# A change to a kernel

A Trainium2 kernel in raw Bass. Each change is traced through the code before it is run; then its result is given, and at the end why.

## The inputs

From the reference program:

~~~python
kernel_name = 'mk_macaron_d1_jaxref_r8_80d7d2'
~~~

The reference program's inputs, by name, type and shape:

~~~text
L0_attn_x: float32 [8, 1024, 128]
L0_attn_Wq: float32 [128, 128]
L0_attn_bq: float32 [128]
L0_attn_Wk: float32 [128, 128]
L0_attn_bk: float32 [128]
L0_attn_Wv: float32 [128, 128]
L0_attn_bv: float32 [128]
L0_attn_Wp: float32 [128, 128]
L0_attn_bp: float32 [128]
L0_ffn_gate_w: float32 [128, 16]
L0_ffn_gate_b: float32 [16]
L0_ffn_w1: float32 [16, 128, 176]
L0_ffn_b1: float32 [16, 176]
L0_ffn_w3: float32 [16, 128, 176]
L0_ffn_b3: float32 [16, 176]
L0_ffn_w2: float32 [16, 176, 128]
L0_ffn_b2: float32 [16, 128]
L0_ffn_sw1: float32 [128, 352]
L0_ffn_sb1: float32 [352]
L0_ffn_sw3: float32 [128, 352]
L0_ffn_sb3: float32 [352]
L0_ffn_sw2: float32 [352, 128]
L0_ffn_sb2: float32 [128]
~~~

## The kernel

This version passes the check below. Parts that the changes do not touch are left out, as marked.

~~~python
from contextlib import ExitStack, contextmanager
import concourse.bass as bass
from concourse import mybir
F32 = mybir.dt.float32
F32R = mybir.dt.float32r
BF16 = mybir.dt.bfloat16
I32 = mybir.dt.int32
U32 = mybir.dt.uint32
ACT = mybir.ActivationFunctionType
ALU = mybir.AluOpType
AX = mybir.AxisListType.X
ds = bass.ds
P = 128
D = 128
HEAD_DIM = 8
E = 16
# ... lines 17 to 19 left out
GROUPS = 8
GT = 8
TILES = GROUPS * GT
TOKENS = TILES * P
K_TOP = 2
SLOT_TILES = TOKENS * K_TOP // P + E
PAIRS = SLOT_TILES // 2
ROW = D + 2
CHUNK = 4
CHUNKS = TILES // CHUNK
FEAT = [(0, 128), (128, 128), (256, 96)]
A0 = 96
# ... lines 32 to 38 stand in the diff
    sems = []
    def sem(name):
        sems.append(nc.alloc_semaphore(name=name))
        return sems[-1]
    yield sem
    nc.clear_and_free_semaphores(sems)
    nc.all_engine_barrier()
def wait(eng, sem, value):
    if not (isinstance(value, int) and value <= 0):
        eng.wait_ge(sem, value)
def build(nc, x, wq, bq, wk, bk, wv, bv, wp, bp, gate_w, gate_b, w1, b1, w3, b3, w2, b2,
          sw1, sb1, sw3, sb3, sw2, sb2, out, xs_dram, ys_dram, resid, x3):
    top = ExitStack()
    with top:
        def sb(name, shape, dt=F32, ctx=top):
            return ctx.enter_context(nc.sbuf_tensor(name, shape, dt))
        def ps(name, shape, ctx, dt=F32):
            return ctx.enter_context(nc.psum_tensor(name, shape, dt))
        def sem(name):
            return top.enter_context(nc.semaphore(name))
# ... lines 59 to 70 left out
        k.gw, k.gb = sb("gw_s", [P, E]), sb("gb_s", [P, E])
        k.ident = sb("ident", [P, P])
        k.onesr = sb("onesr", [33, P], F32R)
# ... lines 74 to 85 stand in the diff
        out_v = out.rearrange("b (p i) d -> p b i d", i=GT)
        resid_v = resid.rearrange("b (p i) d -> p b i d", i=GT)
# ... lines 88 to 90 left out
        for n, src in enumerate((x_v, x3_v)):
            with ExitStack() as ctx:
                xrow = sb(f"xrow{n}", [P, TILES, ROW], ctx=ctx)
# ... lines 94 to 121 stand in the diff
            (raws2[0:97, 2], k.sw2hl[0:97, 2, 0:D], k.sw2hl[0:97, 2, D:2 * D]),
# ... lines 123 to 140 left out
        with nc.Block() as block:
            @block.sync
            def _(sp):
# ... lines 144 to 149 stand in the diff
                pool.memset(k.tri[:], 1.0)
                pool.memset(k.blockdiag[:], 1.0)
# ... lines 152 to 158 stand in the diff
                pool.affine_select(out=k.tri[:], in_=k.tri[:], compare_op=ALU.is_ge, fill=0.0,
                                   base=-1, pattern=[[1, P]], channel_multiplier=-1)
                heads = k.blockdiag[:].rearrange("p (a c) -> p a c", c=HEAD_DIM)
                pool.affine_select(out=heads, in_=heads, compare_op=ALU.is_ge, fill=0.0, base=0,
                                   pattern=[[-HEAD_DIM, D // HEAD_DIM], [0, HEAD_DIM]],
                                   channel_multiplier=1).then_inc(base, 1)
                pool.wait_ge(base, 2)
                pool.affine_select(out=heads, in_=heads, compare_op=ALU.is_ge, fill=0.0,
                                   base=HEAD_DIM - 1,
                                   pattern=[[HEAD_DIM, D // HEAD_DIM], [0, HEAD_DIM]],
# ... lines 169 to 178 stand in the diff
                dve.memset(k.onesr[:].bitcast(F32), 1.0)
                for m, (raw, h, l) in enumerate(halves):
# ... lines 181 to 186 left out
            def _(act):
                for dst, src in smalls:
                    act.dma_start(dst, src).then_inc(small, 16)
                act.wait_ge(loaded, 16 * len(loads))
                for raw, h, _l in halves:
# ... lines 192 to 198 stand in the diff
        st = sb(f"a{n}_st", [P, GT, 6], ctx=ctx)
        mv, ve = sb(f"a{n}_mv", [P, GT, 2], ctx=ctx), sb(f"a{n}_ve", [P, GT], ctx=ctx)
        rs = [sb(f"a{n}_rs{r}", [P, GT], ctx=ctx) for r in range(2)]
        nm = [sb(f"a{n}_nm{r}", [P, GT], ctx=ctx) for r in range(2)]
        lgt, dev, ex = (sb(f"a{n}_{m}", [P, GT, E], ctx=ctx) for m in ("lgt", "dev", "ex"))
        m8, i8 = sb(f"a{n}_m8", [P, GT, 8], ctx=ctx), sb(f"a{n}_i8", [P, GT, 8], U32, ctx)
# ... lines 205 to 210 stand in the diff
            raw2 = [sb(f"raw2{r}", [A0 + 1, 2, 2, D], ctx=ctx) for r in range(2)]
            rawb = [sb(f"rawb{r}", [33, 2, UP], ctx=ctx) for r in range(2)]
        in_ready = [sem(f"a{n}_in{r}") for r in range(2)]
        kept = [sem(f"a{n}_kept{r}") for r in range(2)]
# ... lines 215 to 223 stand in the diff
                step(g, g)
# ... lines 225 to 231 stand in the diff
        def wslices(r, g):
            es = ds(2 * g, 2)
            w13h, w13l = (w[:, ds(2 * g * UP, 2 * UP)] for w in (k.w13h, k.w13l))
            out = [(raw13[r][:].rearrange("p e n -> p (e n)"), w13h, w13l)]
            for c, rows in ((0, A0 + 1), (1, A0)):
                out.append((raw2[r][0:rows, c], k.w2hl[0:rows, c, es, 0:D],
                            k.w2hl[0:rows, c, es, D:2 * D]))
            return out
        with nc.Block() as block:
            @block.sync
# ... lines 242 to 248 stand in the diff
                        (raw13[r][:, :, INTER:UP], w3[es].rearrange("e d n -> d e n")),
# ... lines 250 to 261 left out
                def step(s, g):
                    if s < 0:
                        if weights:
                            sp.wait_ge(zeroed, 1)
                            load_weights(0, 0)
                            load_weights(1, 1)
                    elif s < 8:
                        sp.wait_ge(xh_ready, g + 1)
                        sp.dma_start(xrow[:, ds(g * GT, GT), 0:D], xh[s % 2][:]
# ... lines 271 to 278 stand in the diff
            @block.vector
            def _(dve):
                if weights:
                    for r in range(2):
# ... lines 283 to 288 stand in the diff
                        dve.wait_ge(in_ready[r], turn(s + 1, g if isinstance(g, int) else g + 1,
                                                      r))
                        dve.sem_inc(passed, 1)
# ... lines 292 to 296 left out
                        dve.sem_inc(passed, 1)
                        for t in range(GT):
                            last = dve.bn_aggr(mv[:, t], st[:, t])
                        last.then_inc(aggr, 1)
# ... lines 301 to 307 stand in the diff
                            lgt[:], pl[(s - 1) % 2][:, 0:GT * E].rearrange("p (t e) -> p t e",
                                                                           e=E),
                            k.gb[:].unsqueeze(1).to_broadcast([P, GT, E]), ALU.add
                            ).then_inc(lg_ready, 1)
                        dve.wait_ge(lg_ready, g)
                        dve.sem_inc(passed, 1)
# ... lines 314 to 317 left out
                        dve.sem_inc(passed, 1)
                        for t in range(GT):
                            last = dve.max_index(i8[:, t], m8[:, t], lgt[:, t])
                        last.then_inc(found, 1)
                        wait(dve, ex_ready, g - 1)
                        dve.tensor_tensor(dev[:], lgt[:],
                                          m8[:, :, 0:1].to_broadcast([P, GT, E]), ALU.subtract
                                          ).then_inc(dev_ready, 1)
                        dve.tensor_tensor(r_.second[:, h], m8[:, :, 1], m8[:, :, 0],
                                          ALU.subtract)
                        dve.wait_ge(found, g)
                        dve.tensor_copy(idx[:], i8[:, :, 0:2]).then_inc(idx_ready, 1)
                    if s < 7:
                        dve.wait_ge(rstd, g + 2)
# ... lines 332 to 338 stand in the diff
                        for q, oh in enumerate(r_.onehot):
                            last = dve.tensor_tensor(
                                oh[:, h], iota, idx[:, :, q:q + 1].to_broadcast([P, GT, E]),
                                ALU.is_equal)
# ... lines 343 to 372 stand in the diff
                    act.dma_start(xrow[:, ds(g * GT, GT), 0:D],
                                  src[:, ds(g, 1)].rearrange("p b i d -> p (b i) d")
                                  ).then_inc(in_ready[s % 2], 16)
                load(0, 0)
                load(1, 1)
                def step(s, g):
                    if 0 <= s < 6:
                        load(s + 2, g + 2)
                    if 0 <= s < 8:
# ... lines 382 to 388 stand in the diff
                    if s < 7:
# ... lines 390 to 392 left out
                        if s >= 1:
                            act.wait_ge(kept[r], turn(s + 1, g if isinstance(g, int) else g + 1,
                                                      r) - 16)
                        act.sem_inc(passed, 1)
# ... lines 397 to 412 left out
            def _(pe):
                def step(s, g):
                    if 0 <= s < 8:
                        r = s % 2
                        pe.wait_ge(xt_ready, g + 1)
                        wait(pe, lg_ready, g - 1)
                        for t in range(GT):
                            last = pe.matmul(pl[r][:, t * E:(t + 1) * E],
# ... lines 421 to 426 stand in the diff
                        wait(pe, xt_ready, g)
                        for t in range(GT):
                            last = pe.transpose(pt[r][:, t * P:(t + 1) * P], xh[r][:, t],
# ... lines 430 to 454 stand in the diff
        ah, al = (t(s, [P, 3, 512], F32R) for s in ("ah", "al"))
# ... lines 456 to 467 stand in the diff
        in_ready = [sem(f"s{n}_in{r}") for r in range(2)]
        rx_ready = [sem(f"s{n}_rx{r}") for r in range(2)]
        stored = [sem(f"s{n}_st{r}") for r in range(2)]
        def steps(eng, step, first=-1, after=1):
            for c in range(first, 2):
                step(c, c)
            with eng.Fori(0, 6) as i:
                step(2, 2 * i + 2)
                step(3, 2 * i + 3)
            for c in range(14, CHUNKS + after):
                step(c, c)
# ... lines 479 to 486 left out
        with nc.Block() as block:
            @block.sync
            def _(sp):
# ... lines 490 to 492 left out
                def step(c, cv):
                    r = c % 2
                    if c < CHUNKS - 1:
                        wait(sp, xpose, cv)
                        load_x(c + 1, cv + 1)
                    if c < CHUNKS:
                        wait(sp, outr, cv - 1)
                        sp.dma_start(rx[r][:], chunk_of(src, c, cv)).then_inc(rx_ready[r], 16)
                    if c >= 2:
                        wait(sp, outr, cv - 1)
# ... lines 503 to 536 stand in the diff
            def _(dve):
                links = [0]
                def link(ins):
# ... lines 540 to 576 stand in the diff
                    for f in range(3):
                        m, mv = 3 * c + f, 3 * cv + f
                        if 0 <= c < CHUNKS:
# ... lines 580 to 583 left out
                            dve.scalar_tensor_tensor(
                                act_f[m % 2][0:w], p_hg[(2 * m + 1) % 3][0:w], k.sb13[0:w, 1, f:f + 1],
                                sil[m % 2][0:w], ALU.add, ALU.mult).then_inc(aa, 1)
# ... lines 587 to 597 left out
                        if f == 1 and c >= 1:
# ... lines 599 to 601 left out
                            dve.wait_ge(rx_ready[r], turn(c - 1, cv if isinstance(cv, int)
                                                          else cv - 1, r))
                            if c >= 3:
                                dve.wait_ge(stored[r], turn(c - 1, cv if isinstance(cv, int)
                                                            else cv - 1, r) - 16)
                            dve.scalar_tensor_tensor(rx[r][:], z[:, :, 0:D], 0.5, rx[r][:],
                                                     ALU.mult, ALU.add).then_inc(outh, 1)
                            dve.wait_ge(outh, cv)
# ... lines 610 to 627 stand in the diff
                        if 0 <= c < CHUNKS:
# ... lines 629 to 646 left out
            def _(pe):
                def step(c, cv):
                    for f in range(3):
# ... lines 650 to 675 left out
                        if 2 <= m <= 3 * CHUNKS + 1:
# ... lines 677 to 681 left out
                            for q in range(CHUNK):
                                tok = slice(q * P, (q + 1) * P)
                                z, o = p_z[(m - 2) // 3 % 2][:, q // 2], (q % 2) * 2 * D
                                pe.matmul(z[:, o:o + 2 * D], ah[0:w, g, tok], k.sw2hl[0:w, g],
                                          start=g == 0 and q % 2 == 0, stop=False,
                                          skip_group_check=True)
                                last = pe.matmul(z[:, o:o + D], al[0:w, g, tok],
# ... lines 689 to 706 stand in the diff
        y = [sb(f"e{n}_y{r}", [P, 2, D], ctx=ctx) for r in range(RING)]
# ... lines 708 to 717 left out
        names = ("xpose", "xhi", "xlo", "up", "silu", "aa", "apose", "ahi", "alo", "down", "yhi",
                 "yy", "passed")
        (xpose, xhi, xlo, up, silu, aa, apose, ahi, alo, down, yhi, yy, passed) = (
# ... lines 721 to 727 stand in the diff
                step(j, j)
            with eng.Fori(0, LOOPED) as i:
                for u in range(RING):
                    step(3 + u, RING * i + (3 + u))
            for j in range(3 + RING * LOOPED, last):
                step(j, j)
# ... lines 734 to 751 stand in the diff
                    for r in range(RING):
                        pool.wait_ge(yy, RING * i + (r + 1))
                        pool.sem_inc(passed, 1)
                        for t in range(2):
                            pool.indirect_dma_start(
                                ys, bass.IndirectOffsetOnAxis(
                                    xin[r][:, t, D:D + 1].bitcast(I32), 0),
                                y[r][:, t, :], None).then_inc(sent[r], 16)
                for r in range(RING):
                    pool.wait_ge(sent[r], 32 * (PAIRS // RING))
# ... lines 762 to 821 left out
            def _(pe):
                expert = {}
                def load_experts(first, pairs):
                    expert.clear()
                    _, got = nc.values_load_multi_w_load_instructions(
                        k.tile_expert[0:1, ds(2 * first, 2 * len(pairs))],
                        engines=[mybir.EngineType.PE], min_val=0, max_val=E - 1,
                        skip_runtime_bounds_check_because="a count of 16 compares, at most 15")
                    for q, j in enumerate(pairs):
                        expert[j] = got[2 * q:2 * q + 2]
# ... lines 832 to 839 stand in the diff
                            last = pe.transpose(p_x[:, t * P:(t + 1) * P], xin[s][:, t, 0:D],
                                                k.ident[:])
                        last.then_inc(xpose, 1)
                    if 0 <= j < PAIRS:
                        r = j % 2
                        pe.wait_ge(xlo, jv + 1)
                        wait(pe, aa, jv - 1)
# ... lines 847 to 899 left out
        rs, nm = t2("rs", [P, GT]), t2("nm", [P, GT])
        st, mv = sb("t_st", [P, GT, 6], ctx=ctx), sb("t_mv", [P, GT, 2], ctx=ctx)
        ve = sb("t_ve", [P, GT], ctx=ctx)
# ... lines 903 to 914 left out
        def steps(eng, step):
            for g in (-2, -1, 0, 1):
                step(g, g)
            with eng.Fori(0, 2) as i:
                step(2, 2 * i + 2)
                step(3, 2 * i + 3)
            for g in (6, 7, 8):
                step(g, g)
# ... lines 923 to 932 left out
                def load(g, gv):
                    sp.dma_start(tiles(gv), group(resid, gv)).then_inc(in_ready[g % 2], 16)
                    sp.dma_start(yt[g % 2][:], group(ys, gv)).then_inc(in_ready[g % 2], 16)
# ... lines 936 to 938 left out
                def step(g, gv):
                    if g < 6:
                        wait(sp, s["x2r"], gv + 1)
                        load(g + 2, gv + 2)
                    if g >= 2:
                        store(gv - 2)
# ... lines 945 to 949 left out
                def step(g, gv):
                    r = g % 2
                    if g < 6:
                        turns = 32 * ((g + 2) // 2 + 1) if isinstance(gv, int) else (
                            16 * (gv + 2 - r) + 32)
                        pool.wait_ge(in_ready[r], turns)
                        pool.tensor_tensor(yt[r][:, :, 0:D], yt[r][:, :, 0:D],
                                           yt[r][:, :, D:2 * D], ALU.add).then_inc(s["ysum"], 1)
                    if g >= 1:
                        pool.wait_ge(s["eqr"], gv)
                        pool.tensor_tensor(phq[:], phq[:], rq[:], ALU.add).then_inc(s["phqr"], 1)
                    if g < 6:
                        pool.wait_ge(s["var"], gv + 3)
                        wait(pool, s["xhr"], gv + 1)
                        pool.tensor_tensor(rs[r][:], ve[:], k.nhalf[:], ALU.pow
                                           ).then_inc(s["rstds"], 1)
# ... lines 966 to 994 left out
                        dve.sem_inc(s["passed"], 1)
# ... lines 996 to 1004 left out
                        dve.sem_inc(s["passed"], 1)
# ... lines 1006 to 1123 left out
        rs = [sb(f"c_rs{r}", [P, GT, D], ctx=ctx) for r in range(GROUPS)]
# ... lines 1125 to 1153 left out
def kernel(**inputs):
# ... lines 1155 to 1159 left out
    for name in INS:
        a = np.ascontiguousarray(inputs["L0_" + name])
        arrays["in_" + name] = a
        args.append(nc.dram_tensor("in_" + name, a.shape, mybir.dt.from_np(a.dtype),
# ... lines 1164 to 1170 stand in the diff
    build(nc, *args, xs, ys, resid, x3)
    r = run_bass_kernel_spmd(nc, [arrays], core_ids=[0])
    return r.results[0]["out"]
~~~

## The check

Each version is built for the chip and then run in the instruction-level simulator with its race detector on. The run must end, and the outputs must be finite and agree with the reference within bounds. A version can fail by a data race, a semaphore race, a deadlock, NaN or inf, wrong values, a read of memory that it has not written, or a refusal by the build. The simulator fills memory that was never written with NaN and refuses most reads of bytes that still belong to an earlier tile.

## Change 1, to the kernel above

~~~diff
--- before.py
+++ after.py
@@ -32,7 +32,10 @@
 A1 = INTER - A0
 EPS = 1e-5
 RING = 8
-PADS = 2 * RING
+REGION = TOKENS + P
+RTILES = REGION // P
+PADS = 2 * E
+XS_ROWS = E * REGION + PADS * P
 MAGIC = float(3 << 22)
 @contextmanager
 def phase(nc):
@@ -74,12 +77,12 @@
         k.tri, k.onesb = sb("tri", [P, P], BF16), sb("onesb", [P, P], BF16)
         k.blockdiag = sb("blockdiag", [P, P])
         k.iota_e, k.ones_e = sb("iota_e", [P, E]), sb("ones_e", [P, E])
-        k.iota_j = sb("iota_j", [1, SLOT_TILES])
+        k.iota_j = sb("iota_j", [P, 2])
+        k.region = sb("region", [P, E])
         k.nhalf = sb("nhalf", [P, GT])
         k.tile_expert = sb("tile_expert", [1, SLOT_TILES], I32)
-        k.pads = sb("pads", [P, PADS, ROW])
-        k.s_fill = [sem("fill0"), sem("fill1")]
-        k.xs = xs_dram
+        k.tile_at = sb("tile_at", [1, SLOT_TILES], I32)
+        k.pad_at = sb("pad_at", [1, E], I32)
         setup(nc, k, sb, ps, xs_dram, wq, bq, wk, bk, wv, bv, wp, bp, gate_w, gate_b,
               sw1, sb1, sw3, sb3, sw2, sb2)
         x_v = x.rearrange("b (p i) d -> p b i d", i=GT)
@@ -94,28 +97,27 @@
                 r_ = W()
                 r_.onehot = [sb(f"onehot{n}{q}", [P, TILES, E], BF16, ctx) for q in range(K_TOP)]
                 r_.mask = sb(f"mask{n}", [P, TILES, E], BF16, ctx)
-                r_.ssum, r_.second = (sb(f"{m}{n}", [P, TILES], ctx=ctx)
-                                      for m in ("ssum", "second"))
-                norm_and_gate(nc, k, sb, ps, n, src, xrow, r_,
+                r_.rec, r_.second = (sb(f"{m}{n}", [P, TILES], ctx=ctx)
+                                     for m in ("rec", "second"))
+                r_.slot = [sb(f"slot{n}{q}", [P, TILES], I32, ctx) for q in range(K_TOP)]
+                r_.base = [sb(f"base{n}{q}", [P, E], ctx=ctx) for q in range(2)]
+                norm_and_gate(nc, k, sb, ps, n, src, xrow, r_, xs_dram,
                               (w1, b1, w3, b3, w2, b2) if n == 0 else None)
-                route_and_share(nc, k, sb, ps, n, src, xrow, r_, xs_dram[n], resid_v)
-            experts(nc, k, sb, ps, n, xs_dram[n], ys_dram)
+                share(nc, k, sb, ps, n, src, xrow, r_, xs_dram, resid_v)
+            experts(nc, k, sb, ps, n, xs_dram, ys_dram)
             if n == 0:
                 attention(nc, k, sb, ps, resid_v, ys_v, x3_v)
         combine(nc, k, sb, resid_v, ys_v, out_v)
-FILLS = SLOT_TILES // PADS
-def fill(eng, k, xs, n, a):
-    rows = xs.rearrange("(a j p) c -> p a j c", j=PADS, p=P)
-    eng.dma_start(rows[:, ds(a, 1)].rearrange("p a j c -> p (a j) c"), k.pads[:]
-                  ).then_inc(k.s_fill[n], 16)
 def setup(nc, k, sb, ps, xs_dram, wq, bq, wk, bk, wv, bv, wp, bp, gate_w, gate_b,
           sw1, sb1, sw3, sb3, sw2, sb2):
     with phase(nc) as sem, ExitStack() as ctx:
         raws13 = sb("raws13", [P, 2 * SH], ctx=ctx)
         raws2 = sb("raws2", [P, 3, D], ctx=ctx)
+        pads = sb("pads", [P, PADS, ROW], ctx=ctx)
         rawa = sb("rawa", [33, 6 * D], ctx=ctx)
         zeroed, loaded, small = sem("su_zeroed"), sem("su_loaded"), sem("su_small")
         hi, built, base = sem("su_hi"), sem("su_built"), sem("su_base")
+        padded = sem("su_padded")
         halves = [
             (raws13[:], k.sw13h[:], k.sw13l[:]),
             (raws2[:, 0:2], k.sw2hl[:, 0:2, 0:D], k.sw2hl[:, 0:2, D:2 * D]),
@@ -144,6 +146,10 @@
                 sp.wait_ge(zeroed, 1)
                 for dst, src in loads:
                     sp.dma_start(dst, src).then_inc(loaded, 16)
+                sp.wait_ge(built, 1)
+                sp.dma_start(xs_dram[E * REGION:, :].rearrange("(j p) c -> p j c", p=P), pads[:]
+                             ).then_inc(padded, 16)
+                sp.wait_ge(padded, 16)
             @block.gpsimd
             def _(pool):
                 pool.memset(k.ident[:], 0.0)
@@ -152,7 +158,7 @@
                 pool.memset(k.onesb[:], 1.0)
                 pool.memset(k.ones_e[:], 1.0)
                 pool.memset(k.nhalf[:], -0.5)
-                pool.memset(k.pads[:], 0.0).then_inc(base, 1)
+                pool.memset(pads[:], 0.0).then_inc(base, 1)
                 pool.wait_ge(base, 1)
                 pool.affine_select(out=k.ident[:], in_=k.ident[:], compare_op=ALU.not_equal,
                                    fill=1.0, base=0, pattern=[[-1, P]], channel_multiplier=1)
@@ -169,10 +175,13 @@
                                    channel_multiplier=-1)
                 pool.iota(k.iota_e[:], pattern=[[1, E]], base=0, channel_multiplier=0,
                           allow_small_or_imprecise_dtypes=True)
-                pool.iota(k.iota_j[:], pattern=[[1, SLOT_TILES]], base=0, channel_multiplier=0,
+                pool.iota(k.iota_j[:], pattern=[[P, 2]], base=0, channel_multiplier=1,
                           allow_small_or_imprecise_dtypes=True)
-                pool.iota(k.pads[:, :, D:D + 1].bitcast(I32).rearrange("p j a -> p (j a)"),
-                          pattern=[[P, PADS]], base=TOKENS * K_TOP, channel_multiplier=1)
+                pool.iota(k.region[:], pattern=[[REGION, E]], base=0, channel_multiplier=0,
+                          allow_small_or_imprecise_dtypes=True)
+                pool.iota(pads[:, :, D:D + 1].bitcast(I32).rearrange("p j a -> p (j a)"),
+                          pattern=[[P, PADS]], base=TOKENS * K_TOP, channel_multiplier=1
+                          ).then_inc(built, 1)
             @block.vector
             def _(dve):
                 dve.memset(rawa[:], 0.0).then_inc(zeroed, 1)
@@ -192,7 +201,7 @@
                     act.activation(h, raw, ACT.Copy).then_inc(hi, 1)
                 act.activation(k.bkvp[:], rawa[:], ACT.Copy).then_inc(hi, 1)
                 act.wait_ge(small, 16 * len(smalls))
-def norm_and_gate(nc, k, sb, ps, n, src, xrow, r_, weights):
+def norm_and_gate(nc, k, sb, ps, n, src, xrow, r_, xs, weights):
     with phase(nc) as sem, ExitStack() as ctx:
         xh = [sb(f"a{n}_xh{r}", [P, GT, D], ctx=ctx) for r in range(2)]
         xt = [sb(f"a{n}_xt{r}", [P, GT * P], ctx=ctx) for r in range(2)]
@@ -205,6 +214,11 @@
         idx = sb(f"a{n}_idx", [P, GT, 2], ctx=ctx)
         pt = [ps(f"a{n}_pt{r}", [P, GT * P], ctx) for r in range(2)]
         pl = [ps(f"a{n}_pl{r}", [P, 512], ctx) for r in range(2)]
+        pc = [ps(f"a{n}_pc{r}", [P, 512], ctx) for r in range(2)]
+        ssum = sb(f"a{n}_ssum", [P, GT], ctx=ctx)
+        place = sb(f"a{n}_place", [P, GT, E], ctx=ctx)
+        prod = [sb(f"a{n}_prod{q}", [P, GT, E], ctx=ctx) for q in range(K_TOP)]
+        at = sb(f"a{n}_at", [P, K_TOP, GT], ctx=ctx)
         if weights:
             w1, b1, w3, b3, w2, b2 = weights
             raw13 = [sb(f"raw13{r}", [P, 2, UP], ctx=ctx) for r in range(2)]
@@ -215,9 +229,11 @@
         w_in = [sem(f"a{n}_win{r}") for r in range(2)]
         names = ("stats", "aggr", "var", "rstd", "nmr", "passed", "xh", "xpose", "xt", "gate",
                  "lgr", "maxed", "found", "idxr", "onehots", "devr", "exr", "summed", "whi",
-                 "wlo", "blo", "zeroed")
+                 "blo", "zeroed", "masked", "counted", "placed", "picked", "at",
+                 "slots", "recd", "weighted", "payload", "sent")
         (stats, aggr, var, rstd, nmr, passed, xh_ready, xpose, xt_ready, gate, lg_ready, maxed,
-         found, idx_ready, onehots, dev_ready, ex_ready, summed, whi, wlo, blo, zeroed) = (
+         found, idx_ready, onehots, dev_ready, ex_ready, summed, whi, blo, zeroed, masked, counted, placed, picked, at_ready, slots, recd, weighted, payload,
+         sent) = (
             sem(f"a{n}_{s}") for s in names)
         def steps(eng, step):
             for g in (-1, 0, 1):
@@ -225,7 +241,7 @@
             with eng.Fori(0, 2) as i:
                 step(2, 2 * i + 2)
                 step(3, 2 * i + 3)
-            for g in (6, 7, 8):
+            for g in (6, 7, 8, 9):
                 step(g, g)
         def turn(s, g, r):
             return 16 * (s // 2 + 1) if isinstance(g, int) else 8 * (g - r) + 16
@@ -242,7 +258,6 @@
             def _(sp):
                 def load_weights(s, g):
                     r, es = s % 2, ds(2 * g, 2)
-                    wait(sp, wlo, g - 1)
                     wait(sp, blo, g - 1)
                     parts = [
                         (raw13[r][:, :, 0:INTER], w1[es].rearrange("e d n -> d e n")),
@@ -271,8 +286,6 @@
                                      ).then_inc(kept[s % 2], 16)
                         if weights and 1 <= s < 7:
                             load_weights(s + 1, g + 1)
-                    if weights and s >= 0:
-                        fill(sp, k, k.xs[0], 0, g)
                 steps(sp, step)
                 for r in range(2):
                     sp.wait_ge(kept[r], 16 * GROUPS // 2)
@@ -283,6 +296,7 @@
                         dve.memset(rawb[r][:], 0.0)
                         last = dve.memset(raw2[r][0:32, 1], 0.0)
                     last.then_inc(zeroed, 1)
+                dve.tensor_copy(r_.base[0][:], k.region[:])
                 def step(s, g):
                     if s < 7:
                         r = (s + 1) % 2
@@ -301,7 +315,29 @@
                         dve.wait_ge(aggr, g + 2)
                         dve.tensor_scalar(ve[:], mv[:, :, 1], EPS, None, ALU.add
                                           ).then_inc(var, 1)
-                    if s >= 1:
+                    if s >= 2:
+                        h, base = ds((g - 2) * GT, GT), r_.base[s % 2]
+                        dve.wait_ge(counted, g - 1)
+                        dve.tensor_tensor(
+                            place[:], pc[s % 2][:, 0:GT * E].rearrange("p (t e) -> p t e", e=E),
+                            base[:].unsqueeze(1).to_broadcast([P, GT, E]), ALU.add
+                            ).then_inc(placed, 1)
+                        dve.tensor_tensor(r_.base[(s + 1) % 2][:], base[:],
+                                          pc[s % 2][:, GT * E:(GT + 1) * E], ALU.add)
+                        dve.wait_ge(placed, g - 1)
+                        for q in range(K_TOP):
+                            last = dve.tensor_tensor(prod[q][:], r_.onehot[q][:, h], place[:],
+                                                     ALU.mult)
+                        last.then_inc(picked, 1)
+                        dve.wait_ge(picked, g - 1)
+                        for q in range(K_TOP):
+                            last = dve.reduce_sum(at[:, q], prod[q][:], AX)
+                        last.then_inc(at_ready, 1)
+                        dve.wait_ge(at_ready, g - 1)
+                        for q in range(K_TOP):
+                            last = dve.tensor_copy(r_.slot[q][:, h], at[:, q])
+                        last.then_inc(slots, 1)
+                    if 1 <= s < 9:
                         h = ds((g - 1) * GT, GT)
                         dve.wait_ge(gate, g)
                         dve.tensor_tensor(
@@ -332,7 +368,7 @@
                         dve.scalar_tensor_tensor(nm[(s + 1) % 2][:], mv[:, :, 0], -1.0,
                                                  rs[(s + 1) % 2][:], ALU.mult, ALU.mult
                                                  ).then_inc(nmr, 1)
-                    if s >= 1:
+                    if 1 <= s < 9:
                         h = ds((g - 1) * GT, GT)
                         iota = k.iota_e[:].unsqueeze(1).to_broadcast([P, GT, E])
                         dve.wait_ge(idx_ready, g)
@@ -343,30 +379,44 @@
                         last.then_inc(onehots, 1)
                         dve.wait_ge(onehots, g)
                         dve.tensor_tensor(r_.mask[:, h], r_.onehot[0][:, h], r_.onehot[1][:, h],
-                                          ALU.add)
+                                          ALU.add).then_inc(masked, 1)
                         dve.wait_ge(ex_ready, g)
-                        dve.reduce_sum(r_.ssum[:, h], ex[:], AX).then_inc(summed, 1)
-                    if weights and s >= 1:
+                        dve.reduce_sum(ssum[:], ex[:], AX).then_inc(summed, 1)
+                        dve.wait_ge(summed, g)
+                        dve.reciprocal(r_.rec[:, h], ssum[:]).then_inc(recd, 1)
+                        dve.wait_ge(recd, g)
+                        dve.tensor_scalar(xrow[:, h, D + 1:D + 2], r_.rec[:, h].unsqueeze(2),
+                                          0.5, None, ALU.mult).then_inc(weighted, 1)
+                    if weights and 1 <= s < 9:
                         dve.wait_ge(whi, g)
+                        for raw, hi_, l in wslices((s - 1) % 2, g - 1):
+                            dve.tensor_tensor(l, raw, hi_.bitcast(F32), ALU.subtract)
                         b = k.b13[32:33, ds((g - 1) * 2 * UP, 2 * UP)]
                         dve.tensor_tensor(b, rawb[(s - 1) % 2][32:33].rearrange("p e n -> p (e n)"),
                                           b.bitcast(F32), ALU.subtract).then_inc(blo, 1)
                 steps(dve, step)
             @block.gpsimd
             def _(pool):
-                def step(s, g):
-                    if s < 7:
-                        r = (s + 1) % 2
+                pool.iota(xrow[:, :, D:D + 1].bitcast(I32).rearrange("p (b i) a -> p b (i a)",
+                                                                     i=GT),
+                          pattern=[[2 * GT * P, GROUPS], [2, GT]], base=0,
+                          channel_multiplier=2 * GT).then_inc(payload, 1)
+                pool.wait_ge(payload, 1)
+                for g in range(-1, 10):
+                    if g < 7:
                         pool.wait_ge(var, g + 2)
                         wait(pool, xh_ready, g)
-                        pool.tensor_tensor(rs[r][:], ve[:], k.nhalf[:], ALU.pow
+                        pool.tensor_tensor(rs[(g + 1) % 2][:], ve[:], k.nhalf[:], ALU.pow
                                            ).then_inc(rstd, 1)
-                    if weights and s >= 1:
-                        pool.wait_ge(whi, g)
-                        for raw, h, l in wslices((s - 1) % 2, g - 1):
-                            last = pool.tensor_tensor(l, raw, h.bitcast(F32), ALU.subtract)
-                        last.then_inc(wlo, 1)
-                steps(pool, step)
+                    if g >= 2:
+                        pool.wait_ge(slots, g - 1)
+                        pool.wait_ge(weighted, g - 1)
+                        pool.wait_ge(kept[g % 2], 16 * (g // 2))
+                        for q in range((g - 2) * GT, (g - 1) * GT):
+                            pool.indirect_dma_start(
+                                xs, bass.IndirectOffsetOnAxis(r_.slot[0][:, q:q + 1], 0),
+                                xrow[:, q, :], None).then_inc(sent, 16)
+                pool.wait_ge(sent, 16 * TILES)
             @block.scalar
             def _(act):
                 def load(s, g):
@@ -382,7 +432,7 @@
                         act.wait_ge(xpose, g + 1)
                         wait(act, gate, g - 1)
                         act.activation(xt[s % 2][:], pt[s % 2][:], ACT.Copy).then_inc(xt_ready, 1)
-                    if s >= 1:
+                    if 1 <= s < 9:
                         act.wait_ge(dev_ready, g)
                         wait(act, summed, g - 1)
                         act.activation(ex[:], dev[:], ACT.Exp).then_inc(ex_ready, 1)
@@ -421,6 +471,17 @@
                                              xt[r][:, t * P:(t + 1) * P], k.gw[:], start=True,
                                              stop=True)
                         last.then_inc(gate, 1)
+                    if 1 <= s < 9:
+                        r = (s - 1) % 2
+                        pe.wait_ge(masked, g)
+                        m = r_.mask[:, ds((g - 1) * GT, GT)].rearrange("p t e -> p (t e)")
+                        pe.matmul(pc[r][:, 0:GT * E], k.tri[:], m, start=True, stop=False,
+                                  skip_group_check=True)
+                        for v in range(1, GT + 1):
+                            last = pe.matmul(pc[r][:, v * E:(GT + 1) * E], k.onesb[:],
+                                             m[:, 0:(GT + 1 - v) * E], start=False, stop=v == GT,
+                                             skip_group_check=True)
+                        last.then_inc(counted, 1)
                     if s < 7:
                         r = (s + 1) % 2
                         pe.wait_ge(xh_ready, g + 2)
@@ -430,25 +491,18 @@
                                                 k.ident[:])
                         last.then_inc(xpose, 1)
                 steps(pe, step)
-def route_and_share(nc, k, sb, ps, n, src, xrow, r_, xs, resid):
-    N = TILES * E
+def share(nc, k, sb, ps, n, src, xrow, r_, xs, resid):
     with phase(nc) as sem, ExitStack() as ctx:
         def t(name, shape, dt=F32):
             return sb(f"r{n}_{name}", shape, dt, ctx)
-        mask = r_.mask[:].rearrange("p t e -> p (t e)")
-        rec, wtop, wsec = (t(s, [P, TILES]) for s in ("rec", "wtop", "wsec"))
-        mx = [t(f"mx{q}", [P, TILES]) for q in range(K_TOP)]
-        slot = [t(f"slot{q}", [P, TILES], I32) for q in range(K_TOP)]
+        wtop, wsec = (t(s, [P, TILES]) for s in ("wtop", "wsec"))
         need, ends, starts = (t(s, [P, E]) for s in ("need", "ends", "starts"))
-        texp = t("texp", [1, SLOT_TILES])
+        past, passed_ = t("past", [P, 2, E]), t("passed", [P, 2, E])
+        which, at = t("which", [P, 2]), t("at", [P, 2])
         xs_in = [t(f"xs{r}", [P, CHUNK, D]) for r in range(2)]
         rx = [t(f"rx{r}", [P, CHUNK, D]) for r in range(2)]
         ro = [t(f"ro{r}", [P, CHUNK, D]) for r in range(2)]
         xth = [t(f"xth{r}", [P, 512], F32R) for r in range(2)]
-        with ExitStack() as early:
-            tmp, prod = (sb(f"r{n}_{s}", [P, TILES, E], F32, early) for s in ("tmp", "prod"))
-            tot, incl, carry = (sb(f"r{n}_{s}", [P, E, TILES], F32, early)
-                                for s in ("tot", "incl", "carry"))
         xtl = [t(f"xtl{r}", [P, 512], F32R) for r in range(2)]
         sil = [t(f"sil{r}", [P, 512]) for r in range(2)]
         act_f = [t(f"actf{r}", [P, 512]) for r in range(2)]
@@ -456,12 +510,11 @@
         p_x = ps(f"r{n}_px", [P, 512], ctx)
         p_hg = [ps(f"r{n}_phg{r}", [P, 512], ctx) for r in range(3)]
         p_z = [ps(f"r{n}_pz{r}", [P, 2, 512], ctx) for r in range(2)]
-        p_tot, p_pre = p_z
-        names = ("chain", "tot_mm", "tot_done", "pre_mm", "pre_used", "slots_ready", "w_ready",
-                 "sent0", "payload", "sent1", "exp2",
-                 "carried")
-        (chain, tot_mm, tot_done, pre_mm, pre_used, slots_ready, w_ready, sent0, payload, sent1,
-         exp2, carried) = (sem(f"r{n}_{s}") for s in names)
+        p_tab = p_z[1]
+        names = ("chain", "w_ready", "payload", "sent1", "exp2", "tab_in", "tab_mm", "tab_done",
+                 "padded")
+        (chain, w_ready, payload, sent1, exp2, tab_in, tab_mm, tab_done, padded) = (
+            sem(f"r{n}_{s}") for s in names)
         names = ("xpose", "hi", "lo", "up_h", "up", "silu", "aa", "ahi", "alo", "down", "outr", "outh")
         (xpose, hi, lo, up_h, up, silu, aa, ahi, alo, down, outr, outh) = (
             sem(f"s{n}_{s}") for s in names)
@@ -503,34 +556,37 @@
                         sp.dma_start(chunk_of(resid, c, cv - 2), ro[r][:]
                                      ).then_inc(stored[r], 16)
                 load_x(0, 0)
-                steps(sp, step, first=0, after=2)
+                for c in (0, 1):
+                    step(c, c)
+                sp.wait_ge(tab_done, 1)
+                _, at_ = nc.values_load_multi_w_load_instructions(
+                    k.pad_at[0:1, :], engines=[mybir.EngineType.SP], min_val=0,
+                    max_val=(E - 1) * REGION + TOKENS,
+                    skip_runtime_bounds_check_because="a region's start plus at most its tokens")
+                for e in range(E):
+                    pad = E * REGION + (E + e) * P
+                    sp.dma_start(xs[ds(at_[e], P), :], xs[pad:pad + P, :]).then_inc(padded, 16)
+                with sp.Fori(0, 6) as i:
+                    step(2, 2 * i + 2)
+                    step(3, 2 * i + 3)
+                for c in range(14, CHUNKS + 2):
+                    step(c, c)
+                sp.wait_ge(padded, 16 * E)
                 for r in range(2):
                     sp.wait_ge(stored[r], 16 * CHUNKS // 2)
             @block.gpsimd
             def _(pool):
-                pool.memset(carry[:], 1.0).then_inc(carried, 1)
-                pool.wait_ge(carried, 1)
-                pool.memset(carry[:, :, 0:1], 0.0).then_inc(carried, 1)
-                rows = xrow[:, :, D:D + 1].bitcast(I32).rearrange("p (b i) a -> p b (i a)", i=GT)
-                pool.iota(rows, pattern=[[2 * GT * P, GROUPS], [2, GT]], base=0,
+                pool.iota(xrow[:, :, D:D + 1].bitcast(I32).rearrange("p (b i) a -> p b (i a)",
+                                                                     i=GT),
+                          pattern=[[2 * GT * P, GROUPS], [2, GT]], base=1,
                           channel_multiplier=2 * GT).then_inc(payload, 1)
                 pool.wait_ge(w_ready, 1)
-                pool.wait_ge(k.s_fill[n], 16 * FILLS)
-                pool.wait_ge(slots_ready, 1)
-                pool.wait_ge(payload, 1)
-                for q in range(TILES):
-                    pool.indirect_dma_start(xs, bass.IndirectOffsetOnAxis(slot[0][:, q:q + 1], 0),
-                                            xrow[:, q, :], None).then_inc(sent0, 16)
-                pool.wait_ge(sent0, 16 * TILES)
-                pool.iota(rows, pattern=[[2 * GT * P, GROUPS], [2, GT]], base=1,
-                          channel_multiplier=2 * GT).then_inc(payload, 1)
-                pool.wait_ge(w_ready, 2)
-                pool.wait_ge(slots_ready, 2)
                 pool.tensor_copy(xrow[:, :, D + 1:D + 2], wsec[:].unsqueeze(2)
                                  ).then_inc(payload, 1)
-                pool.wait_ge(payload, 3)
+                pool.wait_ge(payload, 2)
                 for q in range(TILES):
-                    pool.indirect_dma_start(xs, bass.IndirectOffsetOnAxis(slot[1][:, q:q + 1], 0),
+                    pool.indirect_dma_start(xs,
+                                            bass.IndirectOffsetOnAxis(r_.slot[1][:, q:q + 1], 0),
                                             xrow[:, q, :], None).then_inc(sent1, 16)
                 pool.wait_ge(sent1, 16 * TILES)
             @block.vector
@@ -540,37 +596,31 @@
                     links[0] += 1
                     ins.then_inc(chain, 1)
                     dve.wait_ge(chain, links[0])
-                by_te = incl[:].rearrange("p e t -> p t e")
-                link(dve.reciprocal(rec[:], r_.ssum[:]))
-                dve.tensor_scalar(xrow[:, :, D + 1:D + 2], rec[:].unsqueeze(2), 0.5, None,
-                                  ALU.mult).then_inc(w_ready, 1)
                 dve.wait_ge(exp2, 1)
-                dve.scalar_tensor_tensor(wsec[:], rec[:], 0.5, wtop[:], ALU.mult, ALU.mult
+                dve.scalar_tensor_tensor(wsec[:], r_.rec[:], 0.5, wtop[:], ALU.mult, ALU.mult
                                          ).then_inc(w_ready, 1)
-                dve.wait_ge(tot_done, 1)
-                dve.wait_ge(carried, 2)
-                link(dve.tensor_tensor_scan(incl[:].rearrange("p e t -> p (e t)"),
-                                            carry[:].rearrange("p e t -> p (e t)"),
-                                            tot[:].rearrange("p e t -> p (e t)"), 0.0,
-                                            ALU.mult, ALU.add))
-                link(dve.tensor_scalar(need[:], incl[:, :, TILES - 1], 63.5, 1.0 / P, ALU.add,
-                                       ALU.mult))
+                full = r_.base[GROUPS % 2]
+                dve.tensor_copy(k.pad_at[:], full[0:1, :])
+                link(dve.tensor_tensor(need[:], full[:], k.region[:], ALU.subtract))
+                link(dve.tensor_scalar(need[:], need[:], 63.5, 1.0 / P, ALU.add, ALU.mult))
                 link(dve.tensor_scalar(need[:], need[:], MAGIC, MAGIC, ALU.add, ALU.subtract))
                 link(dve.tensor_tensor_scan(ends[:], k.ones_e[:], need[:], 0.0, ALU.mult,
                                             ALU.add))
-                link(dve.tensor_tensor(starts[:], ends[:], need[:], ALU.subtract))
-                link(dve.tensor_tensor(incl[:], incl[:], tot[:], ALU.subtract))
-                link(dve.scalar_tensor_tensor(
-                    incl[:], starts[:].unsqueeze(2).to_broadcast([P, E, TILES]), float(P),
-                    incl[:], ALU.mult, ALU.add))
-                dve.wait_ge(pre_mm, 1)
-                dve.tensor_tensor(tmp[:], p_pre[:].rearrange("p a (t e) -> p (a t) e", e=E),
-                                  by_te, ALU.add).then_inc(pre_used, 1)
-                dve.wait_ge(pre_used, 1)
-                for q in range(K_TOP):
-                    link(dve.tensor_tensor(prod[:], r_.onehot[q][:], tmp[:], ALU.mult))
-                    link(dve.reduce_sum(mx[q][:], prod[:], AX))
-                    dve.tensor_copy(slot[q][:], mx[q][:]).then_inc(slots_ready, 1)
+                for c in range(2):
+                    last = dve.tensor_scalar(past[:, c], ends[:], k.iota_j[:, c:c + 1], None,
+                                             ALU.is_le)
+                link(last)
+                link(dve.tensor_tensor(passed_[:], past[:],
+                                       need[:].unsqueeze(1).to_broadcast([P, 2, E]), ALU.mult))
+                dve.reduce_sum(which[:], past[:], AX)
+                link(dve.reduce_sum(at[:], passed_[:], AX))
+                link(dve.tensor_tensor(at[:], k.iota_j[:], at[:], ALU.subtract))
+                dve.scalar_tensor_tensor(at[:], which[:], float(RTILES), at[:], ALU.mult, ALU.add
+                                         ).then_inc(tab_in, 1)
+                dve.wait_ge(tab_mm, 1)
+                dve.tensor_scalar(k.tile_expert[:], p_tab[0:1, 0, 0:SLOT_TILES], float(E - 1),
+                                  None, ALU.min)
+                dve.tensor_copy(k.tile_at[:], p_tab[0:1, 1, 0:SLOT_TILES]).then_inc(tab_done, 1)
                 dve.memset(ah[96:97, 2].bitcast(F32), 1.0)
                 dve.memset(al[96:97, 2].bitcast(F32), 0.0)
                 def step(c, cv):
@@ -610,18 +660,9 @@
                             dve.scalar_tensor_tensor(ro[r][:], z[:, :, D:2 * D], 0.5, rx[r][:],
                                                      ALU.mult, ALU.add).then_inc(outr, 1)
                 steps(dve, step)
-                link(dve.memset(texp[:], 0.0))
-                for e in range(E):
-                    link(dve.scalar_tensor_tensor(texp[:], k.iota_j[:], ends[0:1, e:e + 1],
-                                                  texp[:], ALU.is_ge, ALU.add))
-                dve.tensor_scalar(k.tile_expert[:], texp[:], float(E - 1), None, ALU.min)
             @block.scalar
             def _(act):
                 act.activation(wtop[:], r_.second[:], ACT.Exp).then_inc(exp2, 1)
-                act.wait_ge(tot_mm, 1)
-                act.activation(tot[:].rearrange("p e t -> p t e"),
-                               p_tot[:].rearrange("p a (t e) -> p (a t) e", e=E), ACT.Copy
-                               ).then_inc(tot_done, 1)
                 def step(c, cv):
                     for f in range(3):
                         m, mv = 3 * c + f, 3 * cv + f
@@ -689,18 +730,16 @@
                                                  k.sw2hl[0:w, g, 0:D], start=False, stop=g == 2,
                                                  skip_group_check=True)
                             last.then_inc(down, 1)
-                for h in range(2):
-                    last = pe.matmul(p_tot[:, h], k.onesb[:], mask[:, h * 512:(h + 1) * 512],
-                                     start=True, stop=True)
-                last.then_inc(tot_mm, 1)
-                for h in range(2):
-                    last = pe.matmul(p_pre[:, h], k.tri[:], mask[:, h * 512:(h + 1) * 512],
-                                     start=True, stop=True)
-                last.then_inc(pre_mm, 1)
                 step(-1, -1)
-                pe.wait_ge(tot_done, 1)
-                pe.wait_ge(pre_used, 1)
-                steps(pe, step, first=0)
+                step(0, 0)
+                pe.wait_ge(tab_in, 1)
+                for m, col in enumerate((which, at)):
+                    pe.matmul(p_tab[0:1, m, 0:P], col[:, 0:1], k.ident[:], start=True, stop=True)
+                    last = pe.matmul(p_tab[0:1, m, P:SLOT_TILES], col[:, 1:2],
+                                     k.ident[:, 0:SLOT_TILES - P], start=True, stop=True)
+                last.then_inc(tab_mm, 1)
+                pe.wait_ge(tab_done, 1)
+                steps(pe, step, first=1)
 def experts(nc, k, sb, ps, n, xs, ys):
     with phase(nc) as sem, ExitStack() as ctx:
         xin = [sb(f"e{n}_x{r}", [P, 2, ROW], ctx=ctx) for r in range(RING)]
@@ -721,7 +760,7 @@
             sem(f"e{n}_{s}") for s in names)
         x_in = [sem(f"e{n}_in{r}") for r in range(RING)]
         sent = [sem(f"e{n}_sent{r}") for r in range(RING)]
-        rows = xs.rearrange("(j t p) c -> p j t c", t=2, p=P)
+        rows = xs.rearrange("(j p) c -> p j c", p=P)
         LOOPED = (PAIRS - RING) // RING
         def steps(eng, step, last):
             for j in range(-1, 3):
@@ -734,18 +773,21 @@
         with nc.Block() as block:
             @block.sync
             def _(sp):
-                for r in range(RING):
-                    sp.dma_start(xin[r][:], rows[:, r]).then_inc(x_in[r], 16)
+                def load(first, free):
+                    _, at = nc.values_load_multi_w_load_instructions(
+                        k.tile_at[0:1, ds(first, 2 * RING)], engines=[mybir.EngineType.SP],
+                        min_val=0, max_val=E * RTILES + E - 1,
+                        skip_runtime_bounds_check_because="a tile of a region, or of the first "
+                        "padding tiles: fewer than 16 tiles are left over")
+                    for r in range(RING):
+                        if free is not None:
+                            sp.wait_ge(sent[r], free)
+                        for t in range(2):
+                            sp.dma_start(xin[r][:, t], rows[:, ds(at[2 * r + t], 1)].rearrange(
+                                "p j c -> p (j c)")).then_inc(x_in[r], 16)
+                load(0, None)
                 with sp.Fori(1, PAIRS // RING) as i:
-                    for r in range(RING):
-                        sp.wait_ge(sent[r], 32 * i)
-                        sp.dma_start(xin[r][:],
-                                     rows[:, ds(RING * i + r, 1)].rearrange(
-                                         "p j t c -> p (j t) c")).then_inc(x_in[r], 16)
-                if n == 0:
-                    for a in range(FILLS):
-                        fill(sp, k, k.xs[1], 1, a)
-                    sp.wait_ge(k.s_fill[1], 16 * FILLS)
+                    load(2 * RING * i, 32 * i)
             @block.gpsimd
             def _(pool):
                 with pool.Fori(0, PAIRS // RING) as i:
@@ -832,8 +874,8 @@
                 def step(j, jv):
                     if j < PAIRS - 1:
                         s = (j + 1) % RING
-                        turns = (16 * ((j + 1) // RING + 1) if isinstance(jv, int)
-                                 else 16 * ((jv + (1 - s)) // RING + 1))
+                        turns = (32 * ((j + 1) // RING + 1) if isinstance(jv, int)
+                                 else 32 * ((jv + (1 - s)) // RING + 1))
                         pe.wait_ge(x_in[s], turns)
                         wait(pe, xlo, jv + 1)
                         for t in range(2):
@@ -1164,7 +1206,7 @@
                                    kind="ExternalInput").ap())
     shape = [GROUPS, GT * P, D]
     args.append(nc.dram_tensor("out", shape, F32, kind="ExternalOutput").ap())
-    xs = [nc.dram_tensor(f"xs{n}", [SLOT_TILES * P, ROW], F32).ap() for n in range(2)]
+    xs = nc.dram_tensor("xs", [XS_ROWS, ROW], F32).ap()
     ys = nc.dram_tensor("ys", [TOKENS * K_TOP + PADS * P, D], F32).ap()
     resid = nc.dram_tensor("resid", shape, F32).ap()
     x3 = nc.dram_tensor("x3", shape, F32).ap()
~~~

### Trace

1. The diff in order.
- Constants: REGION = 8192 + 128 = 8320, RTILES = 65, PADS = 32, XS_ROWS = 16·8320 + 32·128 = 137216.
- Top level: `iota_j` becomes [P, 2]; `region`, `tile_at`, `pad_at` are new; `pads` and `s_fill` leave; one `xs` replaces two; `r_` gains `rec`, `slot`, `base`.
- Setup: a local `pads`, its iota with `built`, and an SP store under `padded`.
- norm_and_gate: `pc` in PSUM, running `base`, slots computed per group, first scatter on the pool queue; low weight halves move from pool to vector; a step 9 is added.
- share: old totals and prefix go; a table is built through `p_tab = p_z[1]` with `tab_in`, `tab_mm`, `tab_done`; SP writes region tails; the PE prologue changes.
- experts: tiles loaded at register offsets, two DMAs per pair, so 32 per turn.
- kernel: `xs` is [XS_ROWS, ROW].

2. Setup. `pool.wait_ge(base, 1)` follows the pads memset, the iota then bumps `built`, and SP waits for `built` before reading `pads`, then for `padded` at 16. Destination rows E·REGION onward hold 32·128 rows, exactly the rest of `xs`. Row ids run from 16384 to 20479, and `ys` has 16384 + 4096 rows. In bounds.

3. PSUM in norm_and_gate: `pt` is 2×2 banks, `pl` 2, `pc` 2. That makes 8, the number the Trainium skill gives per partition, so it fits. The SBUF growth (prod, place, at, slots, base) is about 2.5 KiB against the 8.1 KiB freed by the old `pads`; no space question arises.

4. Counting matmuls. Does the total column 128:144 accumulate on stale data? The tri matmul writes 0:128 with `start=True`; v=1 writes 16:144 with `start=False`. By the Trainium skill's PSUM page the first matmul clears the bank's bits, so 128:144 is overwritten at v=1 and later added to; v=8 writes 128:144 from m[:, 0:16]. Tile t receives tiles 0..t-1, and column block 8 receives all eight. Correct values.

5. Reuse of `pc`. PE step s writes `pc[(s-1)%2]` for group g-1 after `masked >= g`. Vector step s reads `pc[s%2]` for group g-2 after `counted >= g-1`. At s=4, PE writes pc[1] for group 3; its former contents, group 1, were read by vector at step 3, ahead of the `masked` of step 4. Closed by `pe.wait_ge(masked, g)`.

6. `base`: step 2 reads base[0] and writes base[1]; step 9 reads base[1] and writes base[0]. `full = r_.base[GROUPS % 2]` is base[0], the last one. Each new base is issued before `picked`, on which vector waits in the same step, before its next read.

7. First scatter. For g=2, 5, 9 pool asks `kept[g%2] >= 16*(g//2)`, that is 16, 32, 64; group g-2 is store number g//2 of its parity. Could a later store of that parity fill the count early? `act.wait_ge(kept[r], turn(...) - 16)` holds back the overwrite of `xh[r]`, hence the next store. Column D has `payload`, column D+1 has `weighted`, offsets have `slots`. `pool.wait_ge(sent, 16 * TILES)` ends the phase before share rewrites column D. Sound.

8. Table arithmetic. need = round((count+63.5)/128): 0→0, 1→1, 128→1, 129→2. `which` counts ends <= j; `at` = j - sum of needs passed + 65·which. Leftover tiles land at 1040..1055, within max_val 1055. Tails start at most at region + 8192, and 128 rows reach the region's end exactly. Tail writes and slot[1] scatters go to disjoint rows, though no semaphore orders them.

9. Order in share, vector queue. The printed sequence is: `dve.wait_ge(exp2, 1)`, the chain ending `.then_inc(tab_in, 1)`, `dve.wait_ge(tab_mm, 1)`, the table copies with `tab_done`, the memsets of `ah`/`al` row 96, and only then `steps(dve, step)`. So no vector step, not even step(-1), is issued until `tab_mm` is 1.

10. PE queue: `step(-1, -1)`, `step(0, 0)`, `pe.wait_ge(tab_in, 1)`, four table matmuls, `last.then_inc(tab_mm, 1)`. Question: does step(0, 0) need anything from a vector step? Its f loop covers m = 0, 1, 2, numbering as vector's printed `m, mv = 3 * c + f, ...` does; the PE definition itself is left out. At f=2, m=2 meets `if 2 <= m <= 3 * CHUNKS + 1`, and the down matmuls read `ah[0:w, g, tok]` and `al[0:w, g, tok]` for activation block m-2 = 0.

11. Who makes that block? `dve.scalar_tensor_tensor(act_f[m % 2][0:w], p_hg[...], ..., sil[m % 2][0:w], ...).then_inc(aa, 1)`, inside vector's step under `0 <= c < CHUNKS`. Block 0 is thus written by vector step(0). `ah` and `al` are its high and low parts, signalled by `ahi` and `alo`. The exact wait stands in lines 677 to 681, left out, but a matmul that read `ah` before vector step(0) would read unwritten data, so a wait on this chain must stand there in the passing version.

12. Earlier in the same step: the up matmuls use `xth` and `xtl`. The low half is a tensor difference. The printed pool block of share holds no such work, so vector is the likely maker and PE would probably halt at m=0 already. Either place gives the same cycle.

13. The cycle: PE in step(0) waits for work descending from vector step(0); vector waits for `tab_mm >= 1`; its only increment is behind PE's step(0). Could another queue release it? Scalar can turn `act_f` into `ah` only after `aa`; SP stops at `sp.wait_ge(tab_done, 1)` after steps 0 and 1, also behind vector; pool never touches `tab_mm`. In the old code the tot and pre matmuls preceded every PE step and only step(-1), the first transpose, lay before the waits, so it had no such cycle.

14. Experts: 32 per turn agrees with two DMAs of 16, and `load(2 * RING * i, 32 * i)` waits for `sent` of the former turn. `tile_at` comes from share, across a barrier. Nothing new there.

15. Weighing. The unordered tail and scatter writes in `xs` hit disjoint rows and are a lesser risk. The vector–PE cycle around `tab_mm` holds on every schedule, in share of n=0. The forecast is a hang there, before any output is compared.

Verdict before the run: it deadlocks (chance of passing: 5 in 100).

### Result

The version deadlocked.

~~~text
DeadlockException: Deadlock detected!
simulate(): machine quiescent with 26 timeline(s) still parked — deadlock:
  core 0 I-1888: parked on SemWait { wait: SyncWait { sync_type: semaphore, id: 107, ant_name: Some("r0_tab_done"), wait_mode: sem_ge_imm, wait_value: Some(1), wait_reg: None }, receive_overhead_ns: 0 }
  core 0 I-2291: parked on SemWait { wait: SyncWait { sync_type: semaphore, id: 106, ant_name: Some("r0_tab_mm"), wait_mode: sem_ge_imm, wait_value: Some(1), wait_reg: None }, receive_overhead_ns: 7 }
  core 0 I-2498: parked on SemWait { wait: SyncWait { sync_type: semaphore, id: 112, ant_name: Some("s0_up_h"), wait_mode: sem_ge_imm, wait_value: Some(1), wait_reg: None }, receive_overhead_ns: 8 }
[cut]
~~~

## Trying a fix

Steps 12 and 13 found it: I-2291's wait for `r0_tab_mm` at 1 is vector's, I-1888's for `r0_tab_done` is SP's, and I-2498's for `s0_up_h` is likely scalar's. The message is cut before PE. With vector's wait left where it stands, the table matmuls must precede PE's step(0, 0).

~~~diff
--- before.py
+++ after.py
@@ -732,5 +732,4 @@
                             last.then_inc(down, 1)
                 step(-1, -1)
-                step(0, 0)
                 pe.wait_ge(tab_in, 1)
                 for m, col in enumerate((which, at)):
@@ -740,5 +739,5 @@
                 last.then_inc(tab_mm, 1)
                 pe.wait_ge(tab_done, 1)
-                steps(pe, step, first=1)
+                steps(pe, step, first=0)
 def experts(nc, k, sb, ps, n, xs, ys):
     with phase(nc) as sem, ExitStack() as ctx:
~~~

PE now issues only the first transpose before the table matmuls, whose inputs vector makes without any step, so `tab_mm` and then `tab_done` are reached. `first=0` runs step 0 exactly once, and `p_z[1]` is free again by then. SP's steps 0 and 1 need only the first `xpose`. What remains is what the hang hid: register-addressed loads in experts and unordered but disjoint writes to `xs`, where the race detector could still object. Chance of passing: 82 in 100.

The patched version passed the check.

The run confirms that `share` gets past the table in both passes, within the simulator, since the patched version was not run on a chip. The patch cures the cycle and, with vector's wait left where it stands, adds no order beyond need. What it gives up is having PE's step 0 ahead of the table matmuls. Moving vector's `tab_mm` wait and table copies below its step 0 might also serve, but that rests on left-out lines, as did the try's reading of `s0_up_h`.

## Why change 1 failed

The rule comes from the code: an increment must not stand behind work that needs the waiter's later instructions. Before the change, the matmuls behind vector's waits for `tot_done` and `pre_mm` were placed before every PE step, and its waits for `exp2` and `carried` needed no matmul. A chip would hang as well: the Trainium skill's page on hangs lists an unsatisfiable set of semaphore waits as a cause. Not run there.

The trace in hindsight. Steps 9, 10 and 13 decided it, and they hold. Step 3's figure of about 2.5 KiB is loose: the tiles it names come to 2240 bytes, about 2.2 KiB, which changes nothing.

Steps 10 and 11 rested on left-out PE lines when they weighed a halt at m = 2, and so did step 13 for PE's own wait, since the message is cut before PE. Step 12 guessed that vector makes `xtl` and that PE stops at m = 0 already. The `s0_up_h` line favours step 12.

The second risk, tail writes and slot[1] scatters in `xs` without an order, is in the patched version too and raised nothing there. Region tails begin where the counted tokens end, so the rows are disjoint. The passing run also bears out the counting matmuls, the `kept` counts and the 32 per turn, within the simulator.

To carry over. When an instruction that another queue waits for is placed behind other work, check that this work needs nothing, directly or through a third queue, that the waiter issues only after that wait. Here the instruction was the last table matmul, the work was PE's step 0, and the waiter was vector.
